# A change to a kernel

A Trainium2 kernel in raw Bass. Each change is traced through the code before it is run; then its result is given, and at the end why.

## The inputs

The reference program's inputs, by name, type and shape:

~~~text
x: float32 [12500, 16]
src: int32 [412500]
dst: int32 [412500]
edge_attr_8: float32 [412500, 8]
edge_weight1: float32 [412500, 1]
L0_gnn_edge_w: float32 [3, 8, 256]
L0_gnn_edge_b: float32 [3, 256]
L0_gnn_root_w: float32 [3, 16, 16]
L0_gnn_root_b: float32 [3, 16]
L0_gnn_bn_gamma: float32 [2, 16]
L0_gnn_bn_beta: float32 [2, 16]
L0_gnn_pred_w: float32 [16, 16]
L0_gnn_pred_b: float32 [16]
L1_gnn_W: float32 [16, 16]
L1_gnn_b: float32 [16]
~~~

## The kernel

This version passes the check below. Parts that the changes do not touch are left out, as marked.

~~~python
import numpy as np
import concourse.bass as bass
from concourse import mybir
from contextlib import ExitStack
F32, BF16, F16, I32 = mybir.dt.float32, mybir.dt.bfloat16, mybir.dt.float16, mybir.dt.int32
F32R = mybir.dt.float32r
ALU = mybir.AluOpType
ACT = mybir.ActivationFunctionType
AX = mybir.AxisListType
P = 128
N, D, EF, E, LAYERS = 12500, 16, 8, 412500, 3
FB = EF + 1
ROW = FB * D
NB = -(-N // P)
NPAD = NB * P
LAST = N - (NB - 1) * P
T = 26
CHUNKS = 124
STREAM = T * CHUNKS
EPAD = P * STREAM
SLOTS = 2
GB = 7
# ... lines 23 to 43 stand in the diff
        self.sem, self.n = sem, 0
def build(nc, io):
    ctx = ExitStack()
    def sb(name, shape, dt=F32):
        return ctx.enter_context(nc.sbuf_tensor(name, shape, dt))
    def sem(name):
        return Count(ctx.enter_context(nc.semaphore(name)))
    def slots(make, name, *a):
        return [make(f"{name}{s}", *a) for s in range(SLOTS)]
    with ctx:
        conv_table = nc.dram_tensor("conv_table", (NPAD, ROW), F32, kind="Internal").ap()
        max_table = nc.dram_tensor("max_table", (NPAD, D), F32, kind="Internal").ap()
        scanned = nc.dram_tensor("scanned", (EPAD, D), F32, kind="Internal").ap()
        key_rows = nc.dram_tensor("key_rows", (CHUNKS, PE_EDGES), F16, kind="Internal").ap()
        near_rows = nc.dram_tensor("near_rows", (CHUNKS, PE_EDGES), F16, kind="Internal").ap()
        conv_rows = conv_table.rearrange("(b p) c -> p b c", p=P)
        scanned_rows = scanned.rearrange("(p t) c -> p (t c)", p=P)
        src = sb("src", [P, STREAM], I32)
# ... lines 62 to 67 left out
        ident = sb("ident", [P, P])
# ... lines 69 to 71 left out
        conv_w = sb("conv_w", [GB * D + 1, GB * CW])
        lin_w = sb("lin_w", [GB * D + 1, 2, GB * D])
        gamma = sb("gamma", [P, LAYERS - 1, D])
        beta = sb("beta", [P, LAYERS - 1, D])
        ends_i = sb("ends_i", [P, NB], I32)
        rank = sb("rank", [P, 3, NB])
# ... lines 78 to 84 stand in the diff
        sink = sb("sink", [P, 1])
        edge_i = sb("edge_i", [P, 4], I32)
        edge_m = sb("edge_m", [P, 6])
        head_lo = sb("head_lo", [P, P])
        head_hi = sb("head_hi", [P, NB])
        head_lo_i = sb("head_lo_i", [P, 2], I32)
        row_i = sb("row_i", [D, 3, P], I32)
        row_m = sb("row_m", [D, 6, P])
        state = sb("state", [P, D])
        state_row = sb("state_row", [D, P])
        carry_row = sb("carry_row", [D, P])
        carry = sb("carry", [P, D + 1])
        carry_hi = sb("carry_hi", [P, NB, D])
# ... lines 98 to 103 stand in the diff
        zone_lane = sb("zone_lane", [P, ZONES + 1])
        near_mask = sb("near_mask", [P, NEAR, D], BF16)
        keys = slots(sb, "keys", [P, PE_EDGES], F16)
        nears = slots(sb, "nears", [P, PE_EDGES], F16)
# ... lines 108 to 115 stand in the diff
        hs = slots(sb, "hs", [P, GB * D + 1])
        hT = slots(sb, "hT", [GB * D + 1, P])
# ... lines 118 to 124 stand in the diff
        s_w = sem("s_w")
        s_init = sem("s_init")
        s_free = slots(sem, "s_free")
        s_idx = slots(sem, "s_idx")
        s_run = slots(sem, "s_run")
        s_runfree = slots(sem, "s_runfree")
        s_step = sem("s_step")
        s_found = sem("s_found")
        s_hs = slots(sem, "s_hs")
        s_tr = slots(sem, "s_tr")
        s_hT = slots(sem, "s_hT")
        s_mm = slots(sem, "s_mm")
        s_rows = slots(sem, "s_rows")
        s_rowsfree = slots(sem, "s_rowsfree")
        s_keys = sem("s_keys")
        s_hotk = slots(sem, "s_hotk")
        s_gath = sem("s_gath")
        s_pick = sem("s_pick")
# ... lines 143 to 150 stand in the diff
        s_tab = sem("s_tab")
        s_out = sem("s_out")
        tick = {e: sem(f"s_tick_{e}") for e in ("pool", "act", "dve", "pe", "sp")}
        programs = {e: [] for e in ("sync", "gpsimd", "scalar", "vector", "tensor")}
        def on(engine):
            return programs[engine].append
        def gate(eng, who, s, value):
            eng.wait_ge(s.sem, value)
            if who in ("pool", "act", "sp"):
                eng.sem_inc(tick[who].sem, 1)
        def bump(s, n=1):
            s.n += n
            return s.n
        first_loads = [(node_id, io["node_id"]), (row_first, io["row_first"]), (dst, io["dst"]), (x, io["x"]),
                       (ident, io["ident"]), (conv_w, io["conv_w"][0])]
        loads = [(pe_src, io["pe_src"]), (src, io["src"]), (lanes, io["lanes"]),
                 (real, io["real"]), (lin_w, io["lin_w"]), (gamma, io["gamma"]), (beta, io["beta"]),
                 (edge_i, io["borders"]), (zone_lane, io["zone_lane"]), (near_mask, io["near_mask"]),
                 (row_i, io["borders_row"]), (edge_w, io["edge_w"][0])]
# ... lines 170 to 174 left out
        bump(s_in, 16 * len(loads))
        IN_ALL = s_in.n
        FIRST_ALL = bump(s_first, 16 * len(first_loads))
        def step(e, ins):
            ins.then_inc(s_step.sem, 1)
            s_step.n += 1
# ... lines 181 to 196 stand in the diff
            e.wait_ge(s_init.sem, INIT_ALL)
        def vector_same(e):
            step(e, e.memset(same[:, 0:1], 0.0))
            e.tensor_tensor(same[:, 1:STREAM], dst[:, 1:STREAM], dst[:, 0:STREAM - 1], ALU.is_equal)
        def vector_masks(e):
            e.wait_ge(s_in.sem, IN_ALL)
            first, last, prev_last, next_first = (edge_i[:, k:k + 1] for k in range(4))
            tt(e, edge_m[:, 0:1], first, prev_last, ALU.is_equal)
            tt(e, edge_m[:, 1:2], first, last, ALU.is_equal)
            step(e, tt(e, edge_m[:, 2:3], next_first, last, ALU.is_equal))
            step(e, tt(e, edge_m[:, 3:4], edge_m[:, 1:2], edge_m[:, 2:3], ALU.mult))
            step(e, e.tensor_scalar(edge_m[:, 4:5], edge_m[:, 3:4], -1.0, 1.0, ALU.mult, ALU.add))
            e.tensor_scalar(head_lo_i[:, 0:1], first, P - 1, None, ALU.bitwise_and)
            step(e, e.tensor_scalar(head_lo_i[:, 1:2], first, 7, None, ALU.logical_shift_right))
            step(e, e.tensor_copy(edge_m[:, 0:2], head_lo_i[:, 0:2]))
            step(e, e.tensor_scalar(head_lo[:, :], lanes[:, :], edge_m[:, 0:1], edge_m[:, 4:5],
                                    ALU.is_equal, ALU.mult))
            step(e, e.tensor_scalar(head_hi[:, :], lanes[:, 0:NB], edge_m[:, 1:2], None, ALU.is_equal))
            rf, rpl, rpf = (row_i[:, k, :] for k in range(3))
            tt(e, row_m[:, 0, :], rf, rpl, ALU.is_equal)
            step(e, tt(e, row_m[:, 1, :], rpf, rpl, ALU.is_equal))
            step(e, tt(e, row_m[:, 2, :], row_m[:, 0, :], row_m[:, 1, :], ALU.mult))
            e.tensor_scalar(row_m[:, 3, :], row_m[:, 0, :], BIG, -BIG, ALU.mult, ALU.add)
            step(e, e.tensor_scalar(row_m[:, 4, :], row_m[:, 2, :], BIG, -BIG, ALU.mult, ALU.add))
            step(e, e.tensor_scalar(zone_f, pe_src, float(NEAR * P), None, ALU.is_ge))
            for z in range(2, ZONES):
                step(e, e.scalar_tensor_tensor(zone_f, pe_src, float(z * NEAR * P), zone_f, ALU.is_ge, ALU.add))
            step(e, e.scalar_tensor_tensor(pe_tmp, zone_f, -float(NEAR * P), pe_src, ALU.mult, ALU.add))
            step(e, e.tensor_scalar(pe_tmp, pe_tmp, 7, None, ALU.logical_shift_right))
            step(e, e.tensor_copy(keys[1][0:CHUNKS, :], pe_tmp))
            step(e, e.tensor_scalar(pe_src, pe_src, P - 1, None, ALU.bitwise_and))
            e.scalar_tensor_tensor(keys[0][0:CHUNKS, :], zone_f, float(P), pe_src, ALU.mult,
# ... lines 229 to 231 left out
        def masks_and_keys():
            on("vector")(vector_masks)
            v = bump(s_v)
            def sync_keys(e):
                e.wait_ge(s_v.sem, v)
                for ap, half in ((key_rows, keys[0]), (near_rows, keys[1])):
                    e.dma_start(ap, half[0:CHUNKS, :]).then_inc(s_keys.sem, 16)
                e.wait_ge(s_keys.sem, 32)
            on("sync")(sync_keys)
        def credits(name, engine, counts):
            def f(e):
                for c in counts:
                    e.sem_inc(c.sem, 1)
            on(engine)(f)
            for c in counts:
                c.n = 1
        for c in s_free:
            c.n = 1
        credits("sp", "sync", s_runfree + s_rowsfree)
# ... lines 251 to 256 stand in the diff
        for c in s_rows:
            c.n = 1
        def spread(t):
            return t.unsqueeze(2).to_broadcast([P, NB, D])
        def norm_relu():
            a0 = s_a.n
            bump(s_a)
            bump(s_v)
            v0 = s_v.n
            def vec(e):
                step(e, e.tensor_reduce(stat[:, :], x[:, :, :], AX.X, ALU.add))
                step(e, e.tensor_scalar(stat[:, :], stat[:, :], 1.0 / D, None, ALU.mult))
                step(e, tt(e, h[:, :, :], x[:, :, :], spread(stat[:, :]), ALU.subtract))
                step(e, tt(e, tmp[:, :, :], h[:, :, :], h[:, :, :], ALU.mult))
                step(e, e.tensor_reduce(stat2[:, :], tmp[:, :, :], AX.X, ALU.add))
                e.tensor_scalar(stat2[:, :], stat2[:, :], 1.0 / D, LN_EPS, ALU.mult,
# ... lines 273 to 275 left out
                step(e, tt(e, tmp[:, :, :], h[:, :, :], spread(stat2[:, :]), ALU.mult))
# ... lines 277 to 283 left out
        def publish_h():
            bump(s_v)
            on("vector")(lambda e: e.memset(sink[:, :], 0.0).then_inc(s_v.sem, 1))
        def node_product(weights, width, out_fn, store, wait_weights=None):
# ... lines 288 to 290 left out
            per_bank = 512 // width if width * GB > 512 else GB
            pieces = [(k, min(per_bank, GB - k)) for k in range(0, GB, per_bank)]
            store_sems = slots(sem, f"s_store{len(programs['sync'])}_") if store else None
            it = GROUPS // SLOTS
            def act_stage(e, i, s):
                hf = h[:, :, :].rearrange("p b d -> p (b d)")
                e.copy(hs[s][:, 0:GB * D], hf[:, bass.ds((i * SLOTS + s) * GB * D, GB * D)]
                       ).then_inc(s_hs[s].sem, 1)
            def act_pair(e, i, more):
                for s in range(SLOTS):
                    gate(e, "act", s_tr[s], i + (b["tr"][s] + 1))
                    if more:
                        act_stage(e, i + 1, s)
                    gate(e, "act", s_mm[s], i + b["mm"][s])
                    e.copy(hT[s][:, :], pT[s][0:GB * D + 1, 0:P]).then_inc(s_hT[s].sem, 1)
            def act(e):
# ... lines 307 to 310 left out
                with e.Fori(0, it - 1) as i:
# ... lines 312 to 314 left out
            def pe_turn(e, i, s):
                gate(e, "pe", s_hs[s], i + (b["hs"][s] + 1))
                e.transpose(pT[s][0:GB * D + 1, 0:P], hs[s][:, :], ident[:, :]).then_inc(s_tr[s].sem, 1)
            def pe_pair(e, i, more):
                for s in range(SLOTS):
                    gate(e, "pe", s_hT[s], i + (b["hT"][s] + 1))
                    if more:
                        pe_turn(e, i + 1, s)
                    gate(e, "pe", s_rows[s], i + b["rows"][s])
                    for n, (k, m) in enumerate(pieces):
                        ins = e.matmul(pY[s][:, n, 0:m * width], hT[s][:, :],
                                       weights[:, k * width:(k + m) * width], start=True, stop=True)
                    ins.then_inc(s_mm[s].sem, 1)
            def pe(e):
                if wait_weights is not None:
                    e.wait_ge(wait_weights[0].sem, wait_weights[1])
                for s in range(SLOTS):
                    pe_turn(e, 0, s)
                with e.Fori(0, it - 1) as i:
# ... lines 334 to 336 left out
            def vec(e):
                with e.Fori(0, GROUPS // SLOTS) as i:
                    for s in range(SLOTS):
# ... lines 340 to 342 left out
                        for n, (k, m) in enumerate(pieces):
                            ps = pY[s][:, n, 0:m * width].rearrange("p (b c) -> p b c", c=width)
                            ins = out_fn(e, s, ps, i * SLOTS + s, k, m)
                        ins.then_inc(s_rows[s].sem, 1)
            on("vector")(vec)
            if store:
                def sp(e):
                    with e.Fori(0, it) as i:
# ... lines 351 to 354 left out
                        for s in range(SLOTS):
                            gate(e, "sp", store_sems[s], i * 16 + 16)
                            e.sem_inc(s_rowsfree[s].sem, 1)
                    e.sem_inc(s_tab.sem, 1)
# ... lines 359 to 363 left out
        def pool_gather(name, table, width, steps, iters, ready):
            got = slots(sem, f"s_got_{name}")
            b_idx = [c.n for c in s_idx]
            def pool(e):
                for c, v in ready:
                    e.wait_ge(c.sem, v)
                with e.Fori(0, iters) as i:
                    for s in range(SLOTS):
                        gate(e, "pool", s_idx[s], i + (b_idx[s] + 1))
                        for t in range(steps):
                            e.indirect_dma_start(
                                out=G[s][:, t, 0:width], out_offset=None, in_=table[:, :],
                                in_offset=bass.IndirectOffsetOnAxis(ap=idx[s][:, t:t + 1], axis=0)
                            ).then_inc(got[s].sem, 16)
            on("gpsimd")(pool)
            for c in s_free + s_idx:
                bump(c, iters)
            return got
        def node_gather(name, indices, indices_ready, table, width, ready, vec_group):
            b_free = [c.n for c in s_free]
            iters = GROUPS // SLOTS
            def act(e):
                e.wait_ge(s_v.sem, indices_ready)
                with e.Fori(0, iters) as i:
                    for s in range(SLOTS):
                        gate(e, "act", s_free[s], i + b_free[s])
                        e.copy(idx[s][:, 0:GB], indices[:, bass.ds((i * SLOTS + s) * GB, GB)]
                               ).then_inc(s_idx[s].sem, 1)
            on("scalar")(act)
            got = pool_gather(name, table, width, GB, iters, ready)
            def vec(e):
                with e.Fori(0, iters) as i:
                    for s in range(SLOTS):
                        gate(e, "dve", got[s], (i + 1) * (16 * GB))
                        vec_group(e, i, s)
            on("vector")(vec)
        def load_keys(e, keyed, n, s):
            for tile, ap, k in ((keys[s], key_rows, P), (nears[s], near_rows, P)):
                e.dma_start(tile[0:k, :], ap[bass.ds(n, 1), :].to_broadcast([k, PE_EDGES])
                            ).then_inc(keyed[s].sem, 16)
        def hot_zones(e, n, s, zones, b_abs):
            at = n * (2 * ZONES) + (b_abs + zones[0] * 2)
            for k, z in enumerate(zones):
                gate(e, "act", s_abs, at + (k - 1))
                e.activation(apart[k][:, :], keys[s][:, :], ACT.Abs, bias=zone_lane[:, z:z + 1]
                             ).then_inc(s_abs.sem, 1)
            for k, z in enumerate(zones):
                gate(e, "act", s_abs, at + (k + 1))
                e.activation(hot_key[s][:, z, :], apart[k][:, :], ACT.Relu, bias=1.0, scale=-1.0
                             ).then_inc(s_abs.sem, 1)
        def hots_begin(e, keyed, i, s, b_abs):
            gate(e, "act", keyed[s], i * 32 + 32)
            hot_zones(e, i * SLOTS + s, s, (0, 1), b_abs)
        def hots_end(e, i, s, b_abs):
            hot_zones(e, i * SLOTS + s, s, (2, 3), b_abs)
            e.activation(not_near[s][:, :], nears[s][:, :], ACT.Abs,
                         bias=zone_lane[:, ZONES:ZONES + 1], scale=FAR).then_inc(s_hotk[s].sem, 1)
        def first_keys(name):
            keyed = slots(sem, f"s_keyed_{name}")
# ... lines 423 to 433 left out
        def first_hots(keyed):
            b_gath, b_abs = s_gath.n, s_abs.n
            def act(e):
                if b_gath:
                    e.wait_ge(s_gath.sem, b_gath)
                for s in range(SLOTS):
                    hots_begin(e, keyed, 0, s, b_abs)
# ... lines 441 to 451 stand in the diff
                i, s = c
                return (i, 1) if s == 0 else (i + 1, 0)
            def number(c):
                return c[0] * SLOTS + c[1]
            def load_attr(e, c):
                i, s = c
                gate(e, "sp", s_free[s], i + b_free[s])
                e.dma_start(attr[s][:, :, 0:attr_width].rearrange("p t f -> p (t f)")
                            if attr_width == EF else attr1[s],
                            attr_dram[:, bass.ds(number(c) * T * attr_width, T * attr_width)]
                            ).then_inc(loaded[s].sem, 16)
            def run_stored(e, i, s):
                gate(e, "sp", stored[s], i * 16 + 16)
                e.sem_inc(s_runfree[s].sem, 1)
            def sp_body(e, c, more_keys, more_attr, before):
                i, s = c
                if more_keys:
                    gate(e, "sp", s_hotk[s], i + (b_hotk[s] + 2))
                    load_keys(e, keyed, number(c) + 2 * SLOTS, s)
                if more_attr:
                    load_attr(e, (i + 1, s))
                gate(e, "sp", s_run[s], i + b_run[s] + 1)
                e.dma_start(scanned_rows[:, bass.ds(number(c) * T * D, T * D)],
                            run[s][:, :, :].rearrange("p t d -> p (t d)")).then_inc(stored[s].sem, 16)
                if before is not None:
                    run_stored(e, *before)
            def sp(e):
# ... lines 479 to 482 left out
                with e.Fori(1, iters - 2) as i:
                    sp_body(e, (i, 0), True, True, (i - 1, 1))
                    sp_body(e, (i, 1), True, True, (i, 0))
                sp_body(e, (iters - 2, 0), False, True, (iters - 3, 1))
                sp_body(e, (iters - 2, 1), False, True, (iters - 2, 0))
                sp_body(e, (iters - 1, 0), False, False, (iters - 2, 1))
                sp_body(e, (iters - 1, 1), False, False, (iters - 1, 0))
                run_stored(e, iters - 1, 1)
                e.sem_inc(s_tab.sem, 1)
            on("sync")(sp)
            bump(s_tab)
# ... lines 494 to 546 stand in the diff
                for s in range(SLOTS):
                    e.wait_ge(s_rows[s].sem, rows_taken[s])
                pe_hots(e, first)
                for j in range(HEAD):
                    pe_step(e, first, j)
                pe_body(e, first, (0, 1))
                with e.Fori(0, iters - 1) as i:
                    pe_body(e, (i, 1), (i + 1, 0))
# ... lines 555 to 587 stand in the diff
                with e.Fori(1, iters - 1) as i:
                    act_body(e, (i, 0), (i, 1), (i + 1, 0))
                    act_body(e, (i, 1), (i + 1, 0), (i + 1, 1))
                act_body(e, (iters - 1, 0), last, None)
                act_body(e, last, None, None)
# ... lines 593 to 599 stand in the diff
            base = [0]
            def body(e, c, c1, c2, got):
                i, s = c
                n = number(c)
                marks = [0]
                g = G[s]
                def mark(ins):
                    ins.then_inc(s_step.sem, 1)
                    marks[0] += 1
                    return marks[0]
                def need(k):
# ... lines 611 to 617 stand in the diff
                        if c2 is not None:
                            pick(e, c2, j)
                def pool_columns_read():
# ... lines 621 to 667 stand in the diff
                for d in range(D):
                    ins = e.tensor_tensor_scan(run[s][:, :, d], flags, msg[:, :, d],
                                               run[1 - s][:, T - 1, d:d + 1],
                                               ALU.add if is_max else ALU.mult,
                                               ALU.max if is_max else ALU.add)
                    if d == D - 1:
                        ins.then_inc(s_run[s].sem, 1)
                    if d % 8 == 7:
                        head_picks(1 + d // 8)
# ... lines 677 to 693 stand in the diff
                with e.Fori(0, iters - 1) as i:
                    body(e, (i, 0), (i, 1), (i + 1, 0), got)
                    body(e, (i, 1), (i + 1, 0), (i + 1, 1), got)
                body(e, (iters - 1, 0), last, None, got)
                body(e, last, None, None, got)
                s_step.n += MARKS * CHUNKS
            on("vector")(vec)
# ... lines 701 to 714 stand in the diff
                step(e, e.tensor_copy(parts[0][:, 0:NB, :], h[:, :, :]))
                step(e, tt(e, tmp[:, :, :], h[:, :, :], parts[0][:, 0:NB, :].bitcast(F32), ALU.subtract))
                e.tensor_copy(parts[1][:, 0:NB, :], tmp[:, :, :]).then_inc(s_v.sem, 1)
            on("vector")(vec)
            return v
        attr1 = [a[:, :, :].rearrange("p t f -> p (t f)")[:, 0:T] for a in attr]
        def hand_over_vec():
            v = bump(s_v)
            on("vector")(lambda e: e.memset(sink[:, :], 0.0).then_inc(s_v.sem, 1))
            return v
        def last_of(e, level, width):
            r = rank[:, level, :]
            step(e, e.tensor_scalar(r, r, -1.0, 0.0, ALU.add, ALU.max))
            if level:
                step(e, e.scalar_tensor_tensor(r, rank[:, level - 1, :], float(width), r, ALU.mult, ALU.add))
        def compare(e, entries, blocks, nodes_of, out, room=0):
# ... lines 731 to 733 left out
            ins = tt(e, hit, entries, nodes_of.unsqueeze(2).to_broadcast(shape), ALU.is_le)
            return ins, lambda: e.tensor_reduce(out, hit, AX.X, ALU.add)
        HALF = NB // 2
        found = [k[:, :, :].rearrange("p t c -> p (t c)").bitcast(I32)[:, 0:HALF * W1] for k in G]
        def look_up_start():
            v = bump(s_v)
            per = NB // GROUPS * 2
            def vec(e):
                for b in range(0, NB, per):
                    first, count = compare(e, row_first[:, :].unsqueeze(1).to_broadcast([P, per, W0]), per,
                                           node_id[:, b:b + per], rank[:, 0, b:b + per])
                    step(e, first)
# ... lines 746 to 749 left out
            def pool(e):
                e.wait_ge(s_v.sem, v)
                for b in range(NB):
                    e.indirect_dma_start(
                        out=found[b // HALF][:, b % HALF * W1:(b % HALF + 1) * W1], out_offset=None,
                        in_=io["pieces"][:, :],
                        in_offset=bass.IndirectOffsetOnAxis(ap=rank_i[:, b:b + 1], axis=0)
                    ).then_inc(s_found.sem, 16)
            on("gpsimd")(pool)
        def look_up_pieces():
            v = bump(s_v)
            def vec(e):
                e.wait_ge(s_found.sem, 16 * NB)
                per = GB
                for k in range(NB // per):
                    b = k * per
                    rows_k = found[b // HALF].rearrange("p (b w) -> p b w", w=W1)[:, b % HALF:b % HALF + per, :]
                    first, count = compare(e, rows_k, per, node_id[:, b:b + per], rank[:, 1, b:b + per])
                    step(e, first)
# ... lines 769 to 773 left out
        def look_up_edges(pieces_ready):
            def chunk(e, i, s):
                cols = bass.ds((i * SLOTS + s) * GB, GB)
                rows_i = G[s][:, 0:GB, 0:W2].bitcast(I32)
                first, count = compare(e, rows_i, GB, node_id[:, cols], rank[:, 2, cols],
                                       s * GB * W2)
                first.then_inc(s_free[s].sem, 1)
                gate(e, "dve", s_free[s], i + (b_free[s] + 1))
                count()
            b_free = [c.n for c in s_free]
            node_gather("look", rank_i, pieces_ready,
                        io["dst"].rearrange("p (k w) -> (p k) w", w=W2).bitcast(F32), W2, [], chunk)
            v = bump(s_v)
# ... lines 787 to 792 left out
        def nodes(name, is_max, ends_ready):
# ... lines 794 to 799 left out
            def vec_carry(e):
                e.wait_ge(s_run[(CHUNKS - 1) % SLOTS].sem, run_v)
                e.tensor_copy(state[:, :], run_last[:, T - 1, :]).then_inc(s_v.sem, 1)
# ... lines 803 to 816 left out
                e.tensor_tensor(carry_hi[:, :, :], head_hi[:, :].unsqueeze(2).to_broadcast([P, NB, D]),
                                carry[:, 0:D].unsqueeze(1).to_broadcast([P, NB, D]),
                                ALU.mult).then_inc(s_v.sem, 1)
            on("vector")(vec_carry)
            rows_b = [c.n for c in s_rows]
            def pe(e):
                e.wait_ge(s_v.sem, v0 + 1)
                e.transpose(pT[0][0:D, 0:P], state[:, :], ident[:, :]).then_inc(s_p.sem, 1)
                e.wait_ge(s_v.sem, v0 + 2)
                e.transpose(pT[1][:, 0:D], carry_row[:, :], ident[0:D, 0:D]).then_inc(s_p.sem, 1)
# ... lines 827 to 837 left out
            def chunk(e, i, s):
                flat = agg[:, :, :].rearrange("p b d -> p (b d)")
                e.tensor_copy(flat[:, bass.ds((i * SLOTS + s) * GB * D, GB * D)].rearrange("p (b d) -> p b d", d=D),
                              G[s][:, 0:GB, 0:D]).then_inc(s_free[s].sem, 1)
            node_gather(name, ends_i, ends_ready, scanned, D, [(s_tab, tab)], chunk)
            taken = [c.n for c in s_free]
            def vec_fix(e):
                for s in range(SLOTS):
                    e.wait_ge(s_free[s].sem, taken[s])
# ... lines 847 to 850 left out
                if is_max:
                    step(e, e.tensor_scalar(stat[:, :], pY[0][:, 2, 0:NB], BIG, -BIG, ALU.mult, ALU.add))
                    for k in range(4):
                        ins = e.tensor_copy(tflat[:, k * w:(k + 1) * w], pY[k // 2][:, k % 2, 0:w])
# ... lines 855 to 857 left out
                else:
                    for k in range(4):
                        ins = tt(e, flat[:, k * w:(k + 1) * w], flat[:, k * w:(k + 1) * w],
# ... lines 861 to 909 left out
        for layer in range(LAYERS):
            if layer:
                prod = s_prod.n
                nxt = layer
                def load_w(e, prod=prod, nxt=nxt):
                    e.wait_ge(s_prod.sem, prod)
                    e.dma_start(conv_w[:, :], io["conv_w"][nxt]).then_inc(s_w.sem, 16)
                    e.dma_start(edge_w[:, :], io["edge_w"][nxt]).then_inc(s_w.sem, 16)
# ... lines 918 to 941 left out
            else:
                def last_relu(e):
                    step(e, tt(e, agg[:, :, :], agg[:, :, :], root[:, :, :], ALU.add))
# ... lines 945 to 947 left out
        def residual_out(e, s, ps, g, k, m):
            flat = x[:, :, :].rearrange("p b d -> p (b d)")
            there = flat[:, bass.ds(g * (GB * D), GB * D)]
# ... lines 951 to 965 left out
        def to_max(e):
            step(e, e.tensor_scalar(same[:, :], same[:, :], BIG, -BIG, ALU.mult, ALU.add))
# ... lines 968 to 982 left out
        block = ctx.enter_context(nc.Block())
# ... lines 984 to 988 left out
        attach(block.sync, "sync")
        attach(block.gpsimd, "gpsimd")
        attach(block.scalar, "scalar")
        attach(block.vector, "vector")
        attach(block.tensor, "tensor")
def kernel(**inputs):
    import concourse.bacc as _bacc
    from concourse.bass_utils import run_bass_kernel_spmd as _run
    def streams(a, fill):
        a = np.asarray(a).reshape(E, -1)
        out = np.full((EPAD, a.shape[1]), fill, a.dtype)
        out[:E] = a
        return out.reshape(P, -1)
    def diagonal(n, blocks, width, bias):
        out = np.zeros((n * D + 1, n * width), np.float32)
        for b in range(n):
            out[b * D:(b + 1) * D, b * width:(b + 1) * width] = blocks
            out[n * D, b * width:(b + 1) * width] = bias
        return out
    f = {k: np.asarray(v) for k, v in inputs.items()}
    dst = streams(f["dst"], NPAD - 1)
    first, last = dst[:, 0], dst[:, -1]
    none = np.full(1, -1, dst.dtype)
    prev_last, prev_first = np.concatenate([none, last[:-1]]), np.concatenate([none, first[:-1]])
    next_first = np.concatenate([first[1:], none])
    x = np.zeros((NPAD, D), np.float32)
    x[:N] = f["x"]
    conv_w, edge_w = [], []
    for layer in range(LAYERS):
        ew = f["L0_gnn_edge_w"][layer].reshape(EF, D, D).transpose(1, 2, 0)
        eb = f["L0_gnn_edge_b"][layer].reshape(D, D, 1)
        rows = np.concatenate([ew, eb], axis=2).reshape(D, ROW)
# ... lines 1021 to 1027 stand in the diff
    arrays = {
        "src": streams(f["src"], 0), "dst": dst, "attr": streams(f["edge_attr_8"], 0),
        "weight": streams(f["edge_weight1"], 0),
        "x": x.reshape(NB, P, D).transpose(1, 0, 2),
        "ident": np.eye(P, dtype=np.float32),
        "node_id": (order[:, None] + P * np.arange(NB)).astype(np.float32),
        "row_first": np.broadcast_to(dst.reshape(-1)[::W1 * W2], (P, W0)),
        "pieces": dst.reshape(-1)[::W2].reshape(W0, W1),
        "edge_w": np.stack(edge_w),
# ... lines 1037 to 1043 stand in the diff
        "lin_w": lin_w, "conv_w": np.stack(conv_w),
        "gamma": np.broadcast_to(f["L0_gnn_bn_gamma"], (P, LAYERS - 1, D)),
        "beta": np.broadcast_to(f["L0_gnn_bn_beta"], (P, LAYERS - 1, D)),
        "borders": np.stack([first, last, prev_last, next_first], axis=1),
        "borders_row": np.broadcast_to(np.stack([first, prev_last, prev_first]), (D, 3, P)),
    }
# ... lines 1050 to 1055 left out
    got = _run(nc, [arrays], core_ids=[0]).results[0]["out"]
    return np.asarray(got).transpose(1, 0, 2).reshape(NPAD, D)[:N]
~~~

## The check

Each version is built for the chip and then run in the instruction-level simulator with its race detector on. The run must end, and the outputs must be finite and agree with the reference within bounds. A version can fail by a data race, a semaphore race, a deadlock, NaN or inf, wrong values, a read of memory that it has not written, or a refusal by the build. The simulator fills memory that was never written with NaN and refuses most reads of bytes that still belong to an earlier tile.

## Change 1, to the kernel above

~~~diff
--- before.py
+++ after.py
@@ -23,21 +23,19 @@
 GROUPS = NB // GB
 CW = ROW + D
 PER_BANK = 512 // CW
-TP = 8
-TH = 5
-HALVES = ((0, TH), (TH, TP))
-TG = T - TP
+TP_CONV, TP_MAX = 6, 7
+TP_KEYS = max(TP_CONV, TP_MAX)
 ZONES = 4
 NEAR = 25
 BANKS = 4
 HEAD = 4
 W0, W1, W2 = 104, 64, 62
-PE_EDGES = TP * P
+PE_EDGES = TP_KEYS * P
 FAR = 2.0 ** 90
 BIG = 1.5e38
 LN_EPS = BN_EPS = 1e-5
 assert EPAD >= E and E > (P - 1) * STREAM and GROUPS * GB == NB and GROUPS % SLOTS == 0
-assert CHUNKS % SLOTS == 0 and CHUNKS <= P and ZONES * NEAR >= NB and TH * D <= P
+assert CHUNKS % SLOTS == 0 and CHUNKS <= P and ZONES * NEAR >= NB and TP_KEYS * D <= P and TP_CONV >= HEAD + 2
 assert W0 * W1 * W2 == EPAD and STREAM % W2 == 0
 class Count:
     def __init__(self, sem):
@@ -78,7 +76,7 @@
         rank_i = sb("rank_i", [P, NB], I32)
         node_id = sb("node_id", [P, NB])
         row_first = sb("row_first", [P, W0], I32)
-        edge_w = sb("edge_w", [TH * D, TH * ROW])
+        edge_w = sb("edge_w", [TP_CONV * D, TP_CONV * ROW])
         stat = sb("stat", [P, NB])
         stat2 = sb("stat2", [P, NB])
         bn = sb("bn", [P, 4, D])
@@ -98,6 +96,7 @@
         idx = slots(sb, "idx", [P, T], I32)
         G = slots(sb, "gathered", [P, T, ROW])
         attr = slots(sb, "attr", [P, T, EF])
+        pe_attr = slots(sb, "pe_attr", [P, TP_CONV, FB])
         msg = sb("msg", [P, T, D])
         run = slots(sb, "run", [P, T, D])
         parts = [sb(f"part{k}", [P, ZONES * NEAR, D], F32R) for k in range(2)]
@@ -108,8 +107,8 @@
         apart = slots(sb, "apart", [P, PE_EDGES], F16)
         hot_key = slots(sb, "hot_key", [P, ZONES, PE_EDGES], F32R)
         not_near = slots(sb, "not_near", [P, PE_EDGES], BF16)
-        xe = slots(sb, "xe", [P, 2 * TH * D])
-        xeT = sb("xeT", [TH * D, P])
+        xe = slots(sb, "xe", [P, TP_KEYS * D])
+        xeT = sb("xeT", [TP_CONV * D, P])
         dst = G[1][:, :, :].rearrange("p t c -> p (t c)")[:, 0:STREAM].bitcast(I32)
         pe_src, pe_tmp = (t[0:CHUNKS, :, :].rearrange("p b d -> p (b d)")[:, 0:PE_EDGES].bitcast(I32)
                           for t in (agg, tmp))
@@ -118,7 +117,8 @@
         rows = slots(sb, "rows", [P, GB, ROW])
         pT = [ctx.enter_context(nc.psum_tensor(f"pT{s}", [P, 512], F32)) for s in range(SLOTS)]
         pY = [ctx.enter_context(nc.psum_tensor(f"pY{s}", [P, 3, 512], F32)) for s in range(SLOTS)]
-        pE = pY[0]
+        pE = [pY[0][:, 0, 0:3 * ROW], pY[0][:, 1, 0:3 * ROW], pT[0][:, P:P + 2 * ROW]]
+        pA = [pT[1][:, s * 256:s * 256 + T * EF] for s in range(SLOTS)]
         pG = [b[:, 0:NEAR * D] for b in (pY[0][:, 2, :], pY[1][:, 0, :], pY[1][:, 1, :], pY[1][:, 2, :])]
         s_first = sem("s_first")
         s_in = sem("s_in")
@@ -143,8 +143,9 @@
         s_xt = sem("s_xt")
         s_xeT = sem("s_xeT")
         s_prod = sem("s_prod")
-        s_rowsG = sem("s_rowsG")
         s_abs = sem("s_abs")
+        s_factors = sem("s_factors")
+        s_multiplied = sem("s_multiplied")
         s_v = sem("s_v")
         s_p = sem("s_p")
         s_a = sem("s_a")
@@ -181,16 +182,15 @@
             e.wait_ge(s_step.sem, s_step.n)
         def tt(e, out, a, b, op):
             return e.tensor_tensor(out, a, b, op)
-        INIT_ALL = 2 + 2 * SLOTS
+        INIT_ALL = 2 + 3 * SLOTS
         zone_f = nears[0][0:CHUNKS, :]
         def vector_start(e):
             e.memset(ones[:, :], 1.0).then_inc(s_init.sem, 1)
             for s in range(SLOTS):
                 e.memset(hs[s][:, :], 1.0).then_inc(s_init.sem, 1)
                 e.memset(run[s][:, :, :], 0.0).then_inc(s_init.sem, 1)
+                e.memset(pe_attr[s][:, :, :], 1.0).then_inc(s_init.sem, 1)
                 e.sem_inc(s_free[s].sem, 1)
-                if TP < 2 * TH:
-                    e.memset(xe[s][:, TP * D:], 0.0)
                 e.memset(parts[s][:, NB:ZONES * NEAR, :].bitcast(F32), 0.0)
             e.memset(carry[:, D:D + 1], 1.0).then_inc(s_init.sem, 1)
             e.wait_ge(s_first.sem, FIRST_ALL)
@@ -251,6 +251,8 @@
         credits("pe", "tensor", s_tr + s_mm + [s_prod])
         credits("dve", "vector", [s_pick] * BANKS)
         s_pick.n = BANKS
+        credits("dve", "vector", [s_multiplied] * SLOTS)
+        s_multiplied.n = SLOTS
         credits("act", "scalar", [s_abs] * 2)
         s_abs.n = 2
         credits("dve", "vector", s_rows)
@@ -441,11 +443,15 @@
                     hots_end(e, 0, s, b_abs)
             on("scalar")(act)
         def edges(name, table, width, attr_dram, attr_width, ready, is_max, v_parts, keyed):
+            tp = TP_MAX if is_max else TP_CONV
+            tg = T - tp
+            lots = [(k, min(3, tp - k)) for k in range(0, tp, 3)]
             iters = CHUNKS // SLOTS
             first, last = (0, 0), (iters - 1, 1)
             b_free, b_run, b_rf, b_hotk = ([c.n for c in cs] for cs in (s_free, s_run, s_runfree, s_hotk))
-            b_gath, b_pick, b_xt, b_xeT, b_prod, b_rg, b_abs = (
-                c.n for c in (s_gath, s_pick, s_xt, s_xeT, s_prod, s_rowsG, s_abs))
+            b_gath, b_pick, b_xt, b_xeT, b_prod, b_abs = (
+                c.n for c in (s_gath, s_pick, s_xt, s_xeT, s_prod, s_abs))
+            b_fac, b_mul = s_factors.n, s_multiplied.n
             loaded = slots(sem, f"s_attr_{name}")
             stored = slots(sem, f"s_stored_{name}")
             def after(c):
@@ -494,53 +500,46 @@
             def since_bank(j):
                 if j >= BANKS:
                     return BANKS
-                return TP + j - max(k for k in range(TP) if k % BANKS == j)
+                return tp + j - max(k for k in range(tp) if k % BANKS == j)
             def pe_step(e, c, j):
                 i, s = c
                 bank = j % BANKS
-                gate(e, "pe", s_pick, number(c) * TP + (b_pick + j - since_bank(j) + 1))
+                at = (TP_KEYS - tp + j) * P
+                gate(e, "pe", s_pick, number(c) * tp + (b_pick + j - since_bank(j) + 1))
                 for z in range(ZONES):
                     for k, part in enumerate(parts):
-                        e.matmul(pG[bank], hot_key[s][:, z, j * P:(j + 1) * P],
+                        e.matmul(pG[bank], hot_key[s][:, z, at:at + P],
                                  part[:, z * NEAR:(z + 1) * NEAR, :], start=(z == 0 and k == 0), stop=False)
-                e.matmul(pG[bank], not_near[s][:, j * P:(j + 1) * P], near_mask[:, :, :],
+                e.matmul(pG[bank], not_near[s][:, at:at + P], near_mask[:, :, :],
                          start=False, stop=True).then_inc(s_gath.sem, 1)
-            def pe_turn(e, c, half):
+            def pe_turn(e, c):
                 if is_max:
                     return
-                a, b = HALVES[half]
-                gate(e, "pe", s_pick, number(c) * TP + (b + b_pick))
-                e.transpose(pT[0][0:TH * D, 0:P], xe[c[1]][:, a * D:(a + TH) * D], ident[:, :]
-                            ).then_inc(s_xt.sem, 1)
-            def pe_product(e, c, half):
+                gate(e, "pe", s_pick, number(c) * tp + (tp + b_pick))
+                e.transpose(pT[0][0:tp * D, 0:P], xe[c[1]][:, 0:tp * D], ident[:, :]).then_inc(s_xt.sem, 1)
+            def pe_product(e, c):
                 if is_max:
                     return
-                gate(e, "pe", s_xeT, number(c) * 2 + (half + 1 + b_xeT))
-                if not (c is first and half == 0 and b_rg == 0):
-                    gate(e, "pe", s_rowsG, number(c) * 2 + (half + b_rg))
-                for q, (k, m) in enumerate(pieces_of(half)):
-                    ins = e.matmul(pE[:, q, 0:m * ROW], xeT[:, :], edge_w[:, k * ROW:(k + m) * ROW],
+                gate(e, "pe", s_xeT, number(c) + (1 + b_xeT))
+                gate(e, "pe", s_multiplied, number(c) + b_mul)
+                for q, (k, m) in enumerate(lots):
+                    ins = e.matmul(pE[q][:, 0:m * ROW], xeT[:, :], edge_w[:, k * ROW:(k + m) * ROW],
                                    start=True, stop=True)
                 ins.then_inc(s_prod.sem, 1)
             def pe_hots(e, c):
                 gate(e, "pe", s_hotk[c[1]], c[0] + (b_hotk[c[1]] + 1))
             def pe_body(e, c1, c2):
-                for j in range(HEAD, HEAD + 2):
+                for j in range(HEAD, tp):
                     pe_step(e, c1, j)
-                pe_turn(e, c1, 0)
-                for j in range(HEAD + 2, TP - 1):
-                    pe_step(e, c1, j)
-                pe_product(e, c1, 0)
-                pe_step(e, c1, TP - 1)
                 if c2 is not None:
                     pe_hots(e, c2)
                     for j in range(2):
                         pe_step(e, c2, j)
-                pe_turn(e, c1, 1)
+                pe_turn(e, c1)
                 if c2 is not None:
                     for j in range(2, HEAD):
                         pe_step(e, c2, j)
-                pe_product(e, c1, 1)
+                pe_product(e, c1)
             rows_taken = [c.n for c in s_rows]
             def pe(e):
                 e.wait_ge(s_v.sem, v_parts)
@@ -555,33 +554,29 @@
                     pe_body(e, (i + 1, 0), (i + 1, 1))
                 pe_body(e, last, None)
             on("tensor")(pe)
-            def act_turn(e, c, half):
+            def act_turn(e, c):
                 if is_max:
                     return
-                gate(e, "act", s_xt, number(c) * 2 + (half + 1 + b_xt))
-                gate(e, "act", s_prod, number(c) * 2 + (half + b_prod))
-                e.copy(xeT[:, :], pT[0][0:TH * D, 0:P]).then_inc(s_xeT.sem, 1)
-            def act_rows(e, c, half):
+                gate(e, "act", s_xt, number(c) + (1 + b_xt))
+                gate(e, "act", s_prod, number(c) + b_prod)
+                e.copy(xeT[:, :], pT[0][0:tp * D, 0:P]).then_inc(s_xeT.sem, 1)
+            def act_factors(e, c):
+                i, s = c
+                gate(e, "act", loaded[s], i * 16 + 16)
+                gate(e, "act", s_multiplied, number(c) + (b_mul - 1))
                 if is_max:
-                    return
-                i, s = c
-                gate(e, "act", s_free[s], i + b_free[s])
-                gate(e, "act", s_prod, number(c) * 2 + (half + 1 + b_prod))
-                at = TG + HALVES[half][0]
-                for q, (k, m) in enumerate(pieces_of(half)):
-                    ins = e.copy(G[s][:, at + k:at + k + m, :],
-                                 pE[:, q, 0:m * ROW].rearrange("p (t c) -> p t c", c=ROW))
-                ins.then_inc(s_rowsG.sem, 1)
+                    e.copy(pA[s][:, 0:T], attr1[s]).then_inc(s_factors.sem, 1)
+                else:
+                    e.copy(pA[s][:, 0:tg * EF], attr[s][:, 0:tg, :].rearrange("p t f -> p (t f)"))
+                    e.copy(pe_attr[s][:, :, 0:EF], attr[s][:, tg:T, :]).then_inc(s_factors.sem, 1)
             def act_body(e, c1, c2, c3):
+                act_factors(e, c1)
                 if c2 is not None:
                     hots_end(e, *c2, b_abs)
-                act_turn(e, c1, 0)
-                act_rows(e, c1, 0)
+                act_turn(e, c1)
                 if c3 is not None:
-                    gate(e, "act", s_gath, number(c1) * TP + (TP + b_gath))
+                    gate(e, "act", s_gath, number(c1) * tp + (tp + b_gath))
                     hots_begin(e, keyed, *c3, b_abs)
-                act_turn(e, c1, 1)
-                act_rows(e, c1, 1)
             def act(e):
                 act_body(e, (0, 0), None, (1, 0))
                 act_body(e, (0, 1), (1, 0), (1, 1))
@@ -593,7 +588,7 @@
             on("scalar")(act)
             def pick(e, c, j):
                 i, s = c
-                gate(e, "dve", s_gath, number(c) * TP + (b_gath + j + 1))
+                gate(e, "dve", s_gath, number(c) * tp + (b_gath + j + 1))
                 e.tensor_reduce(xe[s][:, j * D:(j + 1) * D], pG[j % BANKS].rearrange("p (r d) -> p d r", d=D),
                                 AX.X, ALU.max).then_inc(s_pick.sem, 1)
             MARKS = 2 if is_max else 4
@@ -611,7 +606,7 @@
                     gate(e, "dve", s_step, n * MARKS + (base[0] + k))
                 def next_picks(*js):
                     for j in js:
-                        if c1 is not None and j < TP:
+                        if c1 is not None:
                             pick(e, c1, j)
                 def head_picks(*js):
                     for j in js:
@@ -621,47 +616,45 @@
                     if c2 is not None:
                         indices(e, (i + 1, s))
                 def all_read():
+                    e.sem_inc(s_multiplied.sem, 1)
                     e.sem_inc(s_free[s].sem, 1)
-                next_picks(4, 5)
-                gate(e, "dve", got[s], i * (16 * TG) + 16 * TG)
-                gate(e, "dve", loaded[s], i * 16 + 16)
+                gate(e, "dve", s_factors, n + (b_fac + 1))
+                gate(e, "dve", got[s], i * (16 * tg) + 16 * tg)
                 if is_max:
-                    by = attr1[s].unsqueeze(2).to_broadcast([P, T, D])
-                    m_g = mark(tt(e, msg[:, 0:TG, :], g[:, 0:TG, 0:D], by[:, 0:TG, :], ALU.mult))
-                    next_picks(6)
-                    gate(e, "dve", s_pick, n * TP + (TP + b_pick))
-                    m_p = mark(tt(e, msg[:, TG:T, :], xe[s][:, 0:TP * D].rearrange("p (t d) -> p t d", d=D),
-                                  by[:, TG:T, :], ALU.mult))
+                    by = pA[s][:, 0:T].unsqueeze(2).to_broadcast([P, T, D])
+                    m_g = mark(tt(e, msg[:, 0:tg, :], g[:, 0:tg, 0:D], by[:, 0:tg, :], ALU.mult))
                     need(m_g)
                     pool_columns_read()
-                    next_picks(7)
+                    gate(e, "dve", s_pick, n * tp + (tp + b_pick))
+                    m_p = mark(tt(e, msg[:, tg:T, :], xe[s][:, 0:tp * D].rearrange("p (t d) -> p t d", d=D),
+                                  by[:, tg:T, :], ALU.mult))
                     need(m_p)
                     all_read()
-                    next_picks(8, 9)
                 else:
-                    def product(a, b):
-                        g4 = g[:, a:b, :].rearrange("p t (d f) -> p t d f", f=FB)[:, :, :, 0:EF]
-                        return mark(tt(e, g4, g4, attr[s][:, a:b, :].unsqueeze(2).to_broadcast(
-                            [P, b - a, D, EF]), ALU.mult))
+                    g4 = g[:, :, :].rearrange("p t (d f) -> p t d f", f=FB)
+                    factors = pA[s][:, 0:tg * EF].rearrange("p (t f) -> p t f", f=EF)
                     def total(a, b):
                         return mark(e.tensor_reduce(
                             msg[:, a:b, :].rearrange("p t d -> p (t d)"),
                             g[:, a:b, :].rearrange("p t (d f) -> p (t d) f", f=FB), AX.X, ALU.add))
-                    m_g = product(0, TG)
-                    next_picks(6)
-                    gate(e, "dve", s_rowsG, n * 2 + (2 + b_rg))
-                    m_p = product(TG, T)
-                    next_picks(7)
+                    m_g = mark(tt(e, g4[:, 0:tg, :, 0:EF], g4[:, 0:tg, :, 0:EF],
+                                  factors.unsqueeze(2).to_broadcast([P, tg, D, EF]), ALU.mult))
                     need(m_g)
-                    m_tg = total(0, TG)
-                    next_picks(8)
+                    m_tg = total(0, tg)
                     need(m_tg)
                     pool_columns_read()
+                    gate(e, "dve", s_prod, n + (1 + b_prod))
+                    for q, (k, m) in enumerate(lots):
+                        at = tg + k
+                        ins = tt(e, g4[:, at:at + m, :, :],
+                                 pE[q][:, 0:m * ROW].rearrange("p (t d f) -> p t d f", d=D, f=FB),
+                                 pe_attr[s][:, k:k + m, :].unsqueeze(2).to_broadcast([P, m, D, FB]), ALU.mult)
+                    m_p = mark(ins)
                     need(m_p)
-                    m_tp = total(TG, T)
-                    next_picks(9)
+                    m_tp = total(tg, T)
                     need(m_tp)
                     all_read()
+                next_picks(*range(HEAD, tp))
                 head_picks(0)
                 gate(e, "dve", s_runfree[s], i + b_rf[s])
                 flags = same[:, bass.ds(n * T, T)]
@@ -677,17 +670,17 @@
                 head_picks(3)
                 gate(e, "dve", s_run[s], i + (b_run[s] + 1))
                 assert marks[0] == MARKS
-            got = pool_gather(name, table, width, TG, iters, ready)
+            got = pool_gather(name, table, width, tg, iters, ready)
             def indices(e, c):
                 i, s = c
-                return e.tensor_scalar(idx[s][:, 0:TG], src[:, bass.ds(number(c) * T, TG)],
+                return e.tensor_scalar(idx[s][:, 0:tg], src[:, bass.ds(number(c) * T, tg)],
                                        0.0, None, ALU.add).then_inc(s_idx[s].sem, 1)
             def vec(e):
                 base[0] = s_step.n
                 for s in range(SLOTS):
                     e.wait_ge(s_free[s].sem, b_free[s])
                     indices(e, (0, s))
-                for j in range(TP):
+                for j in range(tp):
                     pick(e, (0, 0), j)
                 for j in range(HEAD):
                     pick(e, (0, 1), j)
@@ -701,14 +694,13 @@
             for cc in s_run + s_runfree + s_hotk:
                 bump(cc, iters)
             bump(s_abs, CHUNKS * ZONES * 2)
+            bump(s_factors, CHUNKS)
+            bump(s_multiplied, CHUNKS)
             for cc in (s_gath, s_pick):
-                bump(cc, CHUNKS * TP)
+                bump(cc, CHUNKS * tp)
             if not is_max:
-                for cc in (s_xt, s_xeT, s_prod, s_rowsG):
-                    bump(cc, 2 * CHUNKS)
-        def pieces_of(half):
-            m = HALVES[half][1] - HALVES[half][0]
-            return [(k, min(3, m - k)) for k in range(0, m, 3)]
+                for cc in (s_xt, s_xeT, s_prod):
+                    bump(cc, CHUNKS)
         def parts_of_h():
             v = bump(s_v)
             def vec(e):
@@ -1021,7 +1013,7 @@
         block = np.concatenate([rows, f["L0_gnn_root_w"][layer]], axis=1)
         bias = np.concatenate([np.zeros(ROW, np.float32), f["L0_gnn_root_b"][layer]])
         conv_w.append(diagonal(GB, block, CW, bias))
-        edge_w.append(diagonal(TH, block[:, :ROW], ROW, bias[:ROW])[:-1])
+        edge_w.append(diagonal(TP_CONV, block[:, :ROW], ROW, bias[:ROW])[:-1])
     lin_w = np.stack([diagonal(GB, f["L0_gnn_pred_w"], D, f["L0_gnn_pred_b"]),
                       diagonal(GB, f["L1_gnn_W"].T, D, f["L1_gnn_b"])], axis=1)
     order = np.arange(P)
@@ -1037,7 +1029,7 @@
         "zone_lane": -np.concatenate([order[:, None] + P * np.arange(ZONES), FAR * order[:, None]], axis=1
                                      ).astype(np.float32),
         "near_mask": -np.eye(P, NEAR, dtype=np.float32).astype(mybir.dt.np(BF16))[:, :, None].repeat(D, 2),
-        "pe_src": streams(f["src"], 0).reshape(P, CHUNKS, T)[:, :, TG:].transpose(1, 2, 0).reshape(
+        "pe_src": streams(f["src"], 0).reshape(P, CHUNKS, T)[:, :, T - TP_KEYS:].transpose(1, 2, 0).reshape(
             CHUNKS, PE_EDGES),
         "lanes": np.broadcast_to(order.astype(np.float32), (P, P)),
         "real": (order < LAST).astype(np.float32)[:, None],
~~~

### Trace

1. The diff, hunk by hunk.
- Constants: `TP_CONV, TP_MAX = 6, 7`; `PE_EDGES` 1024 to 896; new asserts.
- `edge_w` becomes [96, 864]; new `pe_attr` slots [128, 6, 9]; `xe` [128, 112]; `xeT` [96, 128].
- PSUM: `pE` becomes three views (`pY[0]` banks 0 and 1, `pT[0]`); new `pA[s]` inside `pT[1]`.
- Semaphores: `s_rowsG` goes; `s_factors`, `s_multiplied` come.
- `vector_start`: `pe_attr` set to 1.0, `INIT_ALL` 8, the `xe` memset goes.
- Two credits on `s_multiplied`.
- `edges`: `tp`, `tg`, `lots`, bases `b_fac`, `b_mul`.
- PE: key offset `at`, one `pe_turn` and one `pe_product` per chunk.
- ACT: `act_rows` replaced by `act_factors`, which writes `pA` and `pe_attr`.
- `pick` counts use `tp`.
- DVE `body`: reads `pA`, `pE`, `pe_attr`; picks move after `all_read`.
- `pool_gather` and `indices` use `tg`; bumps; host `edge_w` and `pe_src`.

2. Shapes and space. 7·16 = 112 ≤ 128 and 6 ≥ 4 + 2, so the asserts hold. Conv: `tg` = 20, `lots` = [(0,3),(3,3)], each matmul writes 432 ≤ 512 columns; `pE[2]` is never indexed. `keys`, `nears`, `apart`, `hot_key`, `not_near` shrink by an eighth, more than `edge_w` (+576 B) and `pe_attr` (432 B) add. PSUM allocation stays at 1+1+3+3 = 8 banks.

3. Indices. `pe_src` holds columns 19..25. Conv j = 0 gives `at` = (7−6)·128, column 20 = `tg`; max j = 0 gives `at` = 0, column 19 = `tg`; the last is 768..896 in both. Consistent.

4. Operand legality. The ACT copies write fp32 into PSUM, a 4-byte dtype. The `m_g` product has one PSUM input (`factors`), the `pE` product one (`pE[q]`, with `pe_attr` in SBUF), the max products one (`by`). The Trainium skill, "PSUM — Partial Sum Buffer", allows ScalarE writes of 4-byte types and one PSUM tensor input per VectorE instruction; each use fits.

5. First writes. `pA[s][:, 0:160]` (conv) or `0:26` (max) is written by `act_factors` and read over the same range after `gate(e, "dve", s_factors, n + (b_fac + 1))`. `pe_attr` column 8 comes from the memset; `INIT_ALL` = 1 + 2·3 + 1 = 8 matches the increments. Where the credits stand relative to `vector_start` is in lines left out. The transpose reads `xe[:, 0:96]`, all written by picks 0..5. `g[:, 20:26]` is written over all 9 columns by the `pE` product before `total(tg, T)`, behind `need(m_p)`.

6. `pG` reuse, first pass, `b_pick` = 4. `since_bank` for tp = 6 is 2, 2, 6, 6, 4, 4. Chunk 0 gates: 3, 4, 1, 2, 5, 6; the first four are met by credits. Chunk 1, j = 0: 9, that is pick 4 of chunk 0, the last reader of `pG[0]`; j = 2: 7, pick 2 of chunk 0. For tp = 7: 3, 3, 3, 7; chunk 1, j = 2 needs b+7, pick 6 of chunk 0 on `pG[2]`. Each gate names the previous reader.

7. Can the new order deadlock? DVE prologue picks chunk 0 (s_pick 10), so `pe_turn(0)` at 0 + 6 + 4 = 10 passes; PE then does steps 2, 3 of chunk 1 and DVE finishes its head picks. ACT: `act_factors(0)` needs `s_multiplied` ≥ 1, `act_turn(0)` gives `s_xeT`; `pe_product(0)` needs `s_multiplied` ≥ 2, met by credits. DVE passes `s_prod`, runs `all_read` (3), picks 4, 5 of chunk 1. `hots_end` of chunk 2 follows `act_factors(1)` (≥ 2), so `pe_hots` passes and head pick 0 of chunk 2 gets its `s_gath`. Middle chunk n: `pe_product(n)` needs n+2, given by `all_read(n−1)`, which depends only on product n−1. Last chunk 123: 125 needed, 126 reached, equal to 2 + `bump(s_multiplied, CHUNKS)`. The SP prologue is left out. The printed waits form no cycle.

8. Removed `act_rows` waits. `s_rowsG` guarded `pE` against the next matmul; now `gate(e, "pe", s_multiplied, number(c) + b_mul)` does, and the `sem_inc` in `all_read` follows `need(m_tp)`, itself after `need(m_p)`. The `s_free` gate guarded `G[s]` tail columns; writer and reader are now both DVE with `need` between. The DVE `loaded` gate moved to ACT; the next `load_attr` waits on `s_free[s]`, raised after DVE passed `s_factors`. `pT[0]`: transpose n+1 comes after the `s_xeT` gate of product n. `xe[s]` is refilled by `head_picks` after the `s_prod` gate (conv) or `need(m_p)` (max). These close.

9. `pA` and its bank. `pT[1]` is [128, 512] fp32, 2 KiB per partition, one bank. `pA[0]` is columns 0..207, `pA[1]` columns 256..463, both on all 128 partitions. Is the ACT write of chunk n kept apart from the DVE read of chunk n−1?
- The writer waits `gate(e, "act", s_multiplied, number(c) + (b_mul - 1))` = n+1 in the first pass. The value after `all_read(k)` is k+3, so this needs only k = n−2. That protects the bytes of `pA[s]`, not the bank.
- n = 1: threshold 2, met by credits. Among ACT's earlier gates are `loaded[1]`, `s_xt` ≥ 1 (picks of chunk 0, in the DVE prologue), `s_prod` ≥ 1 (met by the credit) and `s_gath` of chunk 0. All can be met before DVE reaches `body(0)`.
- DVE's `m_g(0)` reads `pA[0]` after `s_factors` ≥ 1 and `got[0]` ≥ 320; it does not wait on the copy into `pA[1]`.
- Middle n: `act_turn(n−1)` needs pick 5 of chunk n−1, issued in `body(n−2)`; `loaded[s]` needs `all_read(n−2)`; the SP path adds `s_run` of n−3. None lies after `m_g(n−1)`. The same holds at n = 123 and in the max pass for `m_g` and `m_p`.
So a ScalarE write and a VectorE read of one bank and quadrant are unordered in both directions. The same PSUM page states that two engines on one bank × quadrant collide even at disjoint columns, and that guarding must be by bank, not by address. This is a PSUM bank conflict.

10. Remaining counts. `s_factors` rises once per chunk (124). `s_xt`, `s_xeT`, `s_prod` rise once per conv chunk; `act_turn(n)` waits n + `b_prod`, product n−1, before overwriting `xeT`. `got` waits (i+1)·16·`tg`, the full count for `tg` DMAs per trip. Marks are 4 and 2. Every increment of `s_multiplied` comes from DVE's own stream, so one increment defines each threshold.

11. Weighing. Build rules, first writes, indices and liveness hold on the printed lines. The one fault is step 9: the missing order between `e.copy(pA[1]...)` and the `m_g` read of `pA[0]` exists on every schedule, from chunk 1 of the first conv pass. The forecast is a data race reported as a bank conflict on `pT[1]`; the version could pass only if the run happened not to expose the conflict at disjoint columns.

Verdict before the run: it fails with a data race (chance of passing: 22 in 100).

### Result

The version failed with a data race.

~~~text
PsumBankConflict: PSUM bank conflict (core 0): DVE READ(pT1) and the earlier Activation WRITE(pT1) both use PSUM bank 1, partitions 0-31, and nothing orders them: the earlier instruction is Activation instruction #55 and engine DVE is only synchronized with Activation instructions through #49.
Prior Instruction I-2141 : ACT TensorCopy out=[dt.float32@pT1_set+256:[[512, 128], [1, 160]]] in=[dt.float32@attr1_set:[[208, 128], [1, 160]]] 
Current Instruction I-3962 : DVE TensorTensor wait:S[s_got_conv00]>=R[DVE_tmp_3959] out=[dt.float32@gathered0_set:[[3744, 128], [9, 320], [1, 8]]] in=[dt.float32@gathered0_set:[[3744, 128], [9, 320], [1, 8]], dt.float32@pT1_set:[[512, 128], [8, 20], [0, 16], [1, 8]]] op=AluOpType.mult  update:S[s_step]++1
~~~

## Trying a fix

Step 9 found this fault. ACT's I-2141 is the copy into `pA[1]`, offset 256 of `pT1`; DVE's I-3962 is the `m_g` read of `pA[0]`. The `b_mul - 1` gate guards a slot's bytes. A repair must order each write after the previous chunk's reads, for the whole bank.

~~~diff
--- before.py
+++ after.py
@@ -564,5 +564,5 @@
                 i, s = c
                 gate(e, "act", loaded[s], i * 16 + 16)
-                gate(e, "act", s_multiplied, number(c) + (b_mul - 1))
+                gate(e, "act", s_multiplied, number(c) + b_mul)
                 if is_max:
                     e.copy(pA[s][:, 0:T], attr1[s]).then_inc(s_factors.sem, 1)
~~~

The copy of chunk n now waits for `all_read(n-1)`, after the last DVE read of `pA`; `s_factors` already orders the other direction. Both credits admit chunk 0, and chunk 123 waits for 125. No cycle shows: `all_read(n-1)` needs `act_turn(n-1)` and `hots_end(n)`, both issued in `act_body` for n-1, before `act_factors(n)`. Left-out prologues and a second, hidden fault remain the risk, a moderate one. Chance of passing: 84 in 100.

The patched version passed the check.

The run confirms that waiting for `all_read(n-1)` cures the conflict without deadlock (not run on a chip). Chunk n's copy no longer overlaps DVE's products of chunk n−1; in conv it waits past `m_g`, the last `pA` read. One forecast detail is false: "both issued in `act_body` for n-1" fails at n = 1, since `act_body(e, (0, 0), None, (1, 0))` issues no `hots_end`; chunk 1's is the `hots_end(e, 0, s, b_abs)` in `first_hots`. In the max pass `act_turn` issues nothing, so only `hots_end(n)` counts there. The words "A repair must order each write after the previous chunk's reads" are too strong: the rule asks only that the two accesses be ordered one way or the other, or lie in different banks or quadrants.

## Why change 1 failed

The Trainium skill, "PSUM — Partial Sum Buffer", sets the rule: engines are kept apart by bank × quadrant, not by address. Before the change DVE read its factors from `attr[s]` in SBUF, so in `edges` this bank had no such pair.

On that page, accesses that overlap in time raise `PSUM_COLLISION`; the colliding read mostly returns wrong data, while a write that collides only with a read landed intact.

The trace in hindsight. Step 9 decided it, and it holds: it named the bank, the gate that waits for `all_read(n−2)` where the bank needs `all_read(n−1)`, and the pair that the run reported. The doubt in step 11, whether a conflict at disjoint columns would be exposed, is settled: it was reported by bank. Step 5 (the place of the credits) and step 7 (the SP prologue) rested on left-out lines; the failing run stopped too early to settle them, and the patched version ran to the end with those lines untouched. Step 7's "which depends only on product n−1" is too narrow: `all_read(n−1)` also waits for `s_factors` and `got`, and the max pass has no product; its conclusion stands. The trace named no second fault, and the patched version showed none.

To carry over. When a change double-buffers a PSUM operand by column offsets, work out which bank each slot lies in. If two slots share a bank × quadrant, every access by one engine must be ordered against every access by the other, whichever columns they use. Here the write waits for the read of the previous chunk; ordering only the uses of the same slot is not enough.
